# A change to a kernel

A Trainium2 kernel in raw Bass. Each change is traced through the code before it is run; then its result is given, and at the end why.

## The inputs

From the reference program:

~~~python
kernel_name = 'mk_xattn_ffn_d4_seqx_r8_94c0ba'
~~~

The reference program's inputs, by name, type and shape:

~~~text
x: float32 [32, 64, 128]
ctx_1024: float32 [32, 64, 128]
L0_xattn_ln1_g: float32 [128]
L0_xattn_ln1_b: float32 [128]
L0_xattn_ln2_g: float32 [128]
L0_xattn_ln2_b: float32 [128]
L0_xattn_Wq: float32 [128, 1024]
L0_xattn_Wkv: float32 [128, 2048]
L0_xattn_Wo: float32 [1024, 128]
L0_ffn_ln_gamma: float32 [128]
L0_ffn_ln_beta: float32 [128]
L0_ffn_fc1_q: int32 [128, 512]
L0_ffn_fc1_scales: float32 [1, 512]
L0_ffn_fc1_bias: float32 [512]
L0_ffn_fc2_q: int32 [512, 128]
L0_ffn_fc2_scales: float32 [4, 128]
L0_ffn_fc2_bias: float32 [128]
L1_xattn_Wq: float32 [128, 128]
L1_xattn_bq: float32 [128]
L1_xattn_Wk: float32 [128, 128]
L1_xattn_bk: float32 [128]
L1_xattn_Wv: float32 [128, 128]
L1_xattn_bv: float32 [128]
L1_xattn_Wo: float32 [128, 128]
L1_xattn_bo: float32 [128]
L1_ffn_w_r1: float32 [128, 32]
L1_ffn_b_r1: float32 [32]
L1_ffn_w_r2: float32 [32, 8]
L1_ffn_b_r2: float32 [8]
L1_ffn_w_h1: float32 [128, 32]
L1_ffn_b_h1: float32 [32]
L1_ffn_w_h2: float32 [32, 1]
L1_ffn_b_h2: float32 [1]
L1_ffn_expert_w1: float32 [8, 256, 64]
L1_ffn_expert_b1: float32 [8, 64]
L1_ffn_expert_w2: float32 [8, 64, 384]
L1_ffn_expert_b2: float32 [8, 384]
L1_ffn_w_s1: float32 [256, 64]
L1_ffn_b_s1: float32 [64]
L1_ffn_w_s2: float32 [64, 384]
L1_ffn_b_s2: float32 [384]
L1_ffn_shared_weight: float32 []
L1_ffn_w_f1: float32 [128, 256]
L1_ffn_b_f1: float32 [256]
L1_ffn_w_f2: float32 [256, 128]
L1_ffn_b_f2: float32 [128]
L1_ffn_integration_weight: float32 [128]
L1_ffn_mu: float32 [128]
L2_xattn_Wq: float32 [128, 128]
L2_xattn_bq: float32 [128]
L2_xattn_Wk: float32 [128, 128]
L2_xattn_bk: float32 [128]
L2_xattn_Wv: float32 [128, 128]
L2_xattn_bv: float32 [128]
L2_xattn_Wo: float32 [128, 128]
L2_xattn_bo: float32 [128]
L2_ffn_W_in: float32 [128, 512]
L2_ffn_b_in: float32 [512]
L2_ffn_W_out: float32 [512, 128]
L2_ffn_b_out: float32 [128]
L3_xattn_Wq: float32 [128, 128]
L3_xattn_bq: float32 [128]
L3_xattn_Wk: float32 [128, 128]
L3_xattn_bk: float32 [128]
L3_xattn_Wv: float32 [128, 128]
L3_xattn_bv: float32 [128]
L3_xattn_Wo: float32 [128, 128]
L3_xattn_bo: float32 [128]
L3_ffn_gate_w: float32 [8, 128]
L3_ffn_weight: float32 [8, 128, 128]
~~~

## The kernel

This version passes the check below. Parts that the changes do not touch are left out, as marked.

~~~python
from contextlib import ExitStack
import numpy as np
import concourse.bass as bass
from concourse import mybir
F32 = mybir.dt.float32
BF16 = mybir.dt.bfloat16
I32 = mybir.dt.int32
U32 = mybir.dt.uint32
ALU = mybir.AluOpType
ACT = mybir.ActivationFunctionType
AX = mybir.AxisListType
B, S, D = 32, 64, 128
P = 128
TILES = B * S // P
# ... lines 15 to 18 left out
H2 = 16
DH2 = D // H2
# ... lines 21 to 23 left out
E, HE = 8, 64
# ... lines 25 to 28 left out
    def __init__(self, n, pair=None):
        self.n, self.pair = n, pair
    def __sub__(self, k):
        return At(self.n - k, self.pair)
    def times(self, a, b=0):
        v = a * self.n + b
        return v if self.pair is None else self.pair * (2 * a) + v
    def valid(self, tiles):
        return 0 <= self.n < tiles
# ... lines 38 to 40 left out
    def plan(self, order, tiles, last):
        fills = Fills({job: b if isinstance(b, tuple) else (b, b) for job, b, _ in order})
        for step in range(tiles + last):
            for job, _, lag in order:
                if 0 <= step - lag < tiles:
                    k = fills.banks[job][(step - lag) % 2]
                    fills.at[job, step - lag] = self.count[k]
                    self.count[k] += 1
        fills.per_pair = [sum((b[0] == k) + (b[1] == k) for b in fills.banks.values()) for k in range(BANKS)]
        return fills
# ... lines 51 to 57 left out
        fills.per_pair = [self.count[k] - start[k] for k in range(BANKS)]
# ... lines 59 to 61 left out
class Fills:
    def __init__(self, banks):
        self.at, self.banks, self.per_pair = {}, banks, None
    def bank(self, job, t):
        return self.banks[job][t.n % 2]
    def before(self, job, t, more=0):
        v = self.at[job, t.n] + more
        return v if t.pair is None else t.pair * self.per_pair[self.bank(job, t)] + v
def run_steps(engine, tiles, last, body):
    lead = last + last % 2
    for n in range(lead):
        body(At(n))
    if tiles > lead:
        with engine.Fori(0, (tiles - lead) // 2) as pair:
            body(At(lead, pair))
            body(At(lead + 1, pair))
    for n in range(max(tiles, lead), tiles + last):
        body(At(n))
# ... lines 80 to 100 left out
CONST, NCONST = pack([("ident", P), ("two", HE), ("head", H2), ("half", 2), ("iota", E), ("m1", P),
                      ("m2", S), ("m3", S), ("sel", EC * P), ("selw", 2 * P)])
def build(nc, A, out, stop=99):
    banks = Banks()
    ctx = ExitStack()
    with ctx:
# ... lines 107 to 124 left out
        const = sb("const", [P, NCONST])
# ... lines 126 to 137 left out
        def mat(table, at, name):
            s, n = at[name]
            return table[:, s:s + n]
        ident = mat(const, CONST, "ident")
# ... lines 142 to 162 left out
        yln = sb("yln", [P, 2, NORMS, D])
# ... lines 164 to 176 left out
        def ps(k, n=512, m=0):
            return psum[:, k, m:m + n]
        full = [sem(f"bank_full{k}") for k in range(BANKS)]
        free = [sem(f"bank_free{k}") for k in range(BANKS)]
        def fill(pe, plan, job, t):
            pe.wait_ge(free[plan.bank(job, t)], plan.before(job, t, 1))
        def filled(eng, plan, job, t):
            eng.wait_ge(full[plan.bank(job, t)], plan.before(job, t, 1))
        def stored(eng, plan, job, t):
            eng.wait_ge(free[plan.bank(job, t)], plan.before(job, t, 2))
        pe_parts, act_parts, dve_parts, pool_parts, sp_parts = [], [], [], [], []
# ... lines 188 to 217 left out
        def pool_setup(pool):
            for k in range(BANKS):
                pool.memset(epsv[:, 0:1] if k % 2 == 0 else epsv[:, 1:2], EPS if k % 2 == 0 else -0.5) \
                    .then_inc(free[k], 1) if k < 2 else pool.sem_inc(free[k], 1)
# ... lines 222 to 251 left out
        def dve_setup(dve):
            have(dve, "const")
            nc.vector.tensor_copy(identb[:, :], ident)
            nc.vector.tensor_copy(m1b[:, :], mat(const, CONST, "m1"))
            for n in range(2):
                m = nc.vector.tensor_copy(m23b[:, n, :].rearrange("p (h k) -> p h k", k=S),
                                          mat(const, CONST, f"m{n + 2}").unsqueeze(1).to_broadcast((P, 8, S)))
            m.then_inc(consts_ready, 1)
            nc.vector.tensor_copy(selb[:, :, :], mat(const, CONST, "sel")[0:96, :])
# ... lines 261 to 266 left out
            nc.vector.tensor_scalar(f0hb[:, :], mat(rows, ROWS, "f0_b2"), 0.5, None, ALU.mult).then_inc(f0_int, 1)
            dve.wait_ge(f0_int, 2)
            nc.vector.scalar_tensor_tensor(out=f0w1[:, :], in0=f0w1[:, :], scalar=-128.0, in1=mat(rows, ROWS, "f0_s1"),
                                           op0=ALU.add, op1=ALU.mult).then_inc(f0w_ready, 1)
            nc.vector.tensor_scalar(f0w2[:, :, :], f0w2[:, :, :], -128.0, 0.5, ALU.add, ALU.mult).then_inc(f0_int, 1)
            dve.wait_ge(f0_int, 4)
            nc.vector.tensor_tensor(f0w2[:, :, :].rearrange("p c d -> p (c d)"), f0w2[:, :, :].rearrange("p c d -> p (c d)"),
                                    mat(rows, ROWS, "f0_s2"), ALU.mult).then_inc(f0w_ready, 1)
        def dve_setup2(dve):
# ... lines 276 to 281 left out
            nc.vector.tensor_scalar(dv("hba"), vec("b_s2", 0), 0.5, None, ALU.mult)
            nc.vector.tensor_scalar(dv("hbg"), vec("b_s2", 2), 0.5, None, ALU.mult)
            nc.vector.tensor_scalar(dv("hbh2"), vec("b_h2"), 0.5, None, ALU.mult)
            nc.vector.tensor_scalar(dv("hiw"), vec("iw"), 0.5, None, ALU.mult)
            dve.wait_ge(sw_tanh, 1)
            nc.vector.tensor_scalar(dv("omsw"), dv("tanh"), -0.5, 0.5, ALU.mult, ALU.add)
            nc.vector.tensor_scalar(dv("sw"), dv("tanh"), 0.5, 0.5, ALU.mult, ALU.add).then_inc(f1_derived_ready, 1)
            dve.wait_ge(loaded_be2, 48)
            link(nc.vector.tensor_copy(be2p[:, 0, :], be2[:, :]))
            link(nc.vector.tensor_tensor(be2[:, :], be2[:, :], be2p[:, 0, :], ALU.subtract))
            link(nc.vector.tensor_copy(be2p[:, 1, :], be2[:, :]))
            link(nc.vector.tensor_tensor(be2[:, :], be2[:, :], be2p[:, 1, :], ALU.subtract))
# ... lines 294 to 297 left out
        pe_parts.append(pe_setup)
        act_parts.append(act_setup)
        dve_parts.append(dve_setup)
        dve_parts.append(dve_setup2)
        pool_parts.append(pool_setup)
        class Norm:
# ... lines 304 to 317 left out
            def root(self, pool, t, base):
                u, n = t.n % 2, t.times(1, base + 1)
                pool.wait_ge(self.var_done, n)
                pool.tensor_tensor(ve[:, u, self.i:self.i + 1], mv[:, u, self.i, 1:2], epsv[:, 0:1], ALU.add) \
# ... lines 322 to 325 left out
            def apply(self, dve, src, t, base):
                u, n = t.n % 2, t.times(1, base + 1)
                dve.wait_ge(self.rstd_done, n)
                nc.vector.tensor_scalar(yln[:, u, self.i, :], src, mv[:, u, self.i, 0:1], rstd[:, u, self.i:self.i + 1],
                                        ALU.subtract, ALU.mult).then_inc(self.y_ready, 1)
        def carry(eng, name):
            eng.sem_inc(sem(f"{name}_carried"), 1)
# ... lines 333 to 339 left out
        def cols(table, t, n=P):
            return table[:, t.n * n:(t.n + 1) * n] if t.pair is None else table[:, bass.ds(t.times(n), n)]
        def xt(t):
            return cols(x_tok, t)
        class Tail:
            def __init__(self, plan, bias, double=False, affine=None, ready=None):
# ... lines 346 to 351 left out
                self.biasbase = 0 if self.prev is None else self.prev.biasbase + len(self.prev.bias) * TILES
                tails.append(self)
            def add(self, dve, t, job="out", scale=None):
                k = self.plan.bank(job, t)
                filled(dve, self.plan, job, t)
                if self.prev is not None and self.prev.bias:
                    n = len(self.prev.bias)
                    dve.wait_ge(bias_added, t.times(n, self.prev.biasbase + n))
                if scale is None:
                    nc.vector.tensor_tensor(xt(t), xt(t), ps(k, P), ALU.add).then_inc(free[k], 1)
                else:
                    nc.vector.scalar_tensor_tensor(out=xt(t), in0=ps(k, P), scalar=scale, in1=xt(t),
                                                   op0=ALU.mult, op1=ALU.add).then_inc(free[k], 1)
                stored(dve, self.plan, job, t)
                if not self.last:
                    normA.stats(dve, xt(t), t, self.base)
            last = False
            def root(self, pool, t):
                normA.root(pool, t, self.base)
            def turned(self, dve, t):
                if t.n >= 2:
                    filled(dve, self.plan, "lnt", t - 2)
            def apply(self, dve, t):
                if not self.double:
                    self.turned(dve, t)
                normA.apply(dve, xt(t), t, self.base)
            def add_bias(self, pool, t):
                n = len(self.bias)
                if n:
                    pool.wait_ge(normA.y_ready, t.times(1, self.base + 1))
                for k, b in enumerate(self.bias):
                    b = yln[:, t.n % 2, 0, :] if isinstance(b, str) else b
                    if k:
                        pool.wait_ge(bias_added, t.times(n, self.biasbase + k))
                    carry(pool, "pool")
                    pool.tensor_tensor(xt(t), xt(t), b, ALU.add).then_inc(bias_added, 1)
            def stats2(self, dve, t):
                dve.wait_ge(normA.y_ready, t.times(1, self.base + 1))
# ... lines 390 to 392 left out
            def apply2(self, dve, t):
                self.turned(dve, t)
                normB.apply(dve, yln[:, t.n % 2, 0, :], t, self.base2)
            def turn(self, pe, t):
                norm, base = (normB, self.base2) if self.double else (normA, self.base)
                k = self.plan.bank("lnt", t)
                fill(pe, self.plan, "lnt", t)
                pe.wait_ge(norm.y_ready, t.times(1, base + 1))
                nc.tensor.transpose(ps(k, P), yln[:, t.n % 2, norm.i, :], ident).then_inc(full[k], 1)
            def store(self, act, t):
                k = self.plan.bank("lnt", t)
                filled(act, self.plan, "lnt", t)
# ... lines 405 to 410 left out
                if self.ready is not None:
                    stored(act, self.plan, "lnt", t)
                    act.sem_inc(self.ready, 1)
        def lnT_of(eng, tail, t):
            if tail.ready is not None:
                eng.wait_ge(tail.ready, t.times(1, 1))
            else:
                stored(eng, tail.plan, "lnt", t)
        a0 = banks.plan([("s0a", 0, 3), ("s0b", 1, 3), ("s1a", 2, 3), ("s1b", 3, 3), ("out", 4, 4),
                         ("q0", 5, 2), ("q1", 6, 2), ("q2", 7, 2), ("q3", 4, 2), ("key", 5, 2),
                         ("lat", 7, 1), ("lnt", 6, 6),
# ... lines 422 to 438 left out
        def a0_pe(pe, step):
            t = step - 3
            if t.valid(TILES):
                u = t.n % 2
                for b in range(2):
                    for half in range(2):
                        job = f"s{b}{'ab'[half]}"
                        fill(pe, a0, job, t)
                        if b == 0 and half == 0:
                            for c in range(4):
                                stored(pe, a0, f"q{c}", t)
                        for j in range(4):
                            h = 8 * half + 2 * j
# ... lines 452 to 455 left out
            if t.valid(TILES):
                u = t.n % 2
                fill(pe, a0, "out", t)
# ... lines 459 to 464 left out
            if t.valid(TILES):
                u = t.n % 2
                stored(pe, a0, "lat", t)
                for c in range(4):
                    fill(pe, a0, f"q{c}", t)
                    for j in range(4):
                        m = nc.tensor.matmul(ps(a0.bank(f"q{c}", t), P, j * P), sclA[:, 4 * c + j, :], kvT[:, u, :, S:P],
                                             start=True, stop=True)
                    m.then_inc(full[a0.bank(f"q{c}", t)], 1)
                fill(pe, a0, "key", t)
                for b in range(2):
                    m = nc.tensor.transpose(ps(a0.bank("key", t), P, b * P), kvT[:, u, b, :], ident)
                m.then_inc(full[a0.bank("key", t)], 1)
            t = step - 1
            if t.valid(TILES):
                u = t.n % 2
                fill(pe, a0, "lat", t)
                pe.wait_ge(normC.y_ready, t.times(1, 1))
                nc.tensor.transpose(ps(a0.bank("lat", t), P), yln[:, u, normC.i, :], ident)
                pe.wait_ge(norm02.y_ready, t.times(1, 1))
                nc.tensor.transpose(ps(a0.bank("lat", t), P, P), yln[:, u, norm02.i, :], ident).then_inc(full[a0.bank("lat", t)], 1)
# ... lines 486 to 489 left out
            if t.valid(TILES):
                u = t.n % 2
                for b in range(2):
                    for half in range(2):
                        job = f"t{b}{'ab'[half]}"
                        fill(pe, a0, job, t)
                        pe.wait_ge(a0_probs, t.times(4, 2 * b + half + 1))
# ... lines 497 to 550 left out
        def a0_dve(dve, step):
            t = step - 3
            if t.valid(TILES):
                for b in range(2):
                    filled(dve, a0, f"s{b}a", t)
                    filled(dve, a0, f"s{b}b", t)
                    nc.vector.tensor_reduce(negmax0[:, b, :], psum[:, 2 * b:2 * b + 2, :].rearrange("p a (g k) -> p (a g) k", g=4),
                                            AX.X, ALU.max, negate=True).then_inc(a0_max, 1)
# ... lines 559 to 571 left out
            if t.valid(TILES):
                stored(dve, a0, "s0a", t)
                stored(dve, a0, "s0b", t)
                nc.vector.reciprocal(rsum0[:, 0, :], sum0[:, 0, :]).then_inc(a0_rsum, 1)
# ... lines 576 to 579 left out
            if t.valid(TILES):
                stored(dve, a0, "s1a", t)
                stored(dve, a0, "s1b", t)
                nc.vector.reciprocal(rsum0[:, 1, :], sum0[:, 1, :]).then_inc(a0_rsum, 1)
# ... lines 584 to 608 left out
        def a0_pool(pool, step):
# ... lines 610 to 619 left out
            for b in range(2):
                t = step - 3
                if t.valid(TILES):
                    pool.wait_ge(a0_rsum, t.times(2, b + 1))
                    for half in range(2):
                        g = slice(4 * half, 4 * half + 4)
                        pool.tensor_tensor(p0[:, b, g, :], e0[:, b, g, :], rsum0[:, b, g].unsqueeze(2).to_broadcast((P, 4, P)),
                                           ALU.mult).then_inc(a0_probs, 1)
# ... lines 628 to 701 left out
        def wgt(n, w):
            return mat(wa, WA, f"a{n}{w}")
        def a1_pe(pe, step):
# ... lines 705 to 719 left out
            if t.valid(TILES):
# ... lines 721 to 723 left out
                nc.tensor.matmul(ps(k, D), y1[:, u, :], wgt(1, "o"), start=True, stop=True).then_inc(full[k], 1)
            t = step
            if t.valid(TILES):
# ... lines 727 to 734 left out
                nc.tensor.matmul(ps(k, P), wgt(1, "q"), cols(lnT, t), start=True, stop=True).then_inc(full[k], 1)
                k = a1.bank("v", t)
                fill(pe, a1, "v", t)
                nc.tensor.matmul(ps(k, P), ctile[:, u, :], wgt(1, "v"), start=True, stop=True).then_inc(full[k], 1)
# ... lines 739 to 742 left out
            if t.valid(TILES):
# ... lines 744 to 746 left out
                nc.tensor.transpose(ps(k, P), p1[:, u, :], ident).then_inc(full[k], 1)
# ... lines 748 to 770 left out
        def a1_dve(dve, step):
            t = step - 1
            if t.valid(TILES):
                u, k = t.n % 2, a1.bank("s", t)
                filled(dve, a1, "s", t)
                nc.vector.tensor_reduce(sm1[:, u, 0:1], ps(k, P), AX.X, ALU.max, negate=True).then_inc(a1_max, 1)
            t = step - 2
            if t.valid(TILES):
                u, k = t.n % 2, a1.bank("att", t)
                filled(dve, a1, "att", t)
                nc.vector.scalar_tensor_tensor(out=y1[:, u, :], in0=ps(k, P), scalar=vec("a1_bv"), in1=cols(lnT, t),
                                               op0=ALU.add, op1=ALU.add).then_inc(free[k], 1)
# ... lines 783 to 788 left out
            if t.valid(TILES):
                u = t.n % 2
                stored(dve, a1, "s", t)
                nc.vector.reciprocal(sm1[:, u, 2:3], sm1[:, u, 1:2]).then_inc(a1_rsum, 1)
                dve.wait_ge(a1_rsum, t.times(1, 1))
                nc.vector.tensor_scalar(p1[:, u, :], e1[:, u, :], sm1[:, u, 2:3], None, ALU.mult).then_inc(a1_probs, 1)
# ... lines 795 to 863 left out
        def s1(name):
# ... lines 865 to 873 left out
        def tiles_ready(eng, tail, t):
            eng.wait_ge(free[tail.plan.banks["lnt"][0]], t.times(TC, tail.plan.at["lnt", 0] + TC + 1))
        def w1(name, a=0, b=None, rows_=P):
            s0, n = W1F[name]
# ... lines 878 to 946 left out
                                m = nc.tensor.matmul(ps(k), w1("e2", c * 384 + p * D, c * 384 + (p + 1) * D), f1_Hm[:, n, s, c, :],
                                                     start=False, stop=c == EC - 1)
# ... lines 949 to 1025 left out
        def f1_dve(dve, x, t, chain):
# ... lines 1027 to 1032 left out
            if x == "L":
# ... lines 1034 to 1043 left out
                nc.vector.tensor_tensor(f1_d[:, n, :], f1_m8[:, n, :, 1], f1_m8[:, n, :, 0], ALU.subtract).then_inc(f1_gap[n], 1)
# ... lines 1045 to 1054 left out
                for s, sign in ((0, -0.5), (1, 0.5)):
                    nc.vector.tensor_scalar(f1_w[:, n, :, s], f1_th[:, n, :], sign, 0.5, ALU.mult, ALU.add).then_inc(f1_weights[n], 1)
            if x[0] == "M":
                for s in range(2):
                    for c in range(EC):
# ... lines 1060 to 1063 left out
                        nc.vector.tensor_tensor(f1_Hm[:, n, s, c, :], f1_H[:, n, c, :], ps(k), ALU.mult).then_inc(free[k], 1)
            if x[0] == "C":
# ... lines 1066 to 1069 left out
                nc.vector.tensor_scalar(f1_N[n], f1_X[:, n, :], -1.0, vec("mu"), ALU.mult, ALU.add).then_inc(f1_err[n], 1)
# ... lines 1071 to 1076 left out
                if it:
                    v = f1_V[:, n, :].unsqueeze(1).to_broadcast((P, 3, C1))
                    link(nc.vector.scalar_tensor_tensor(out=f1_ta[n], in0=f1_ta[n], scalar=1.0, in1=v, op0=ALU.add, op1=ALU.mult))
# ... lines 1080 to 1082 left out
                if it:
                    link(nc.vector.scalar_tensor_tensor(out=f1_lb[:, n, :, :], in0=f1_ta[n], scalar=0.5, in1=f1_lb[:, n, :, :],
                                                        op0=ALU.mult, op1=ALU.add))
                link(nc.vector.tensor_tensor(f1_lb[:, n, :, :], f1_lb[:, n, :, :], f1_cw[:, n, :, :], ALU.mult))
                link(nc.vector.scalar_tensor_tensor(out=f1_tg[:, n, :, :], in0=f1_tg[:, n, :, :], scalar=1.0, in1=f1_lb[:, n, :, :],
                                                    op0=ALU.add, op1=ALU.mult))
                link(nc.vector.tensor_tensor(f1_tg[:, n, 0, :], f1_tg[:, n, 0, :], f1_tg[:, n, 1, :], ALU.add))
                link(nc.vector.tensor_tensor(f1_tg[:, n, 0, :], f1_tg[:, n, 0, :], f1_tg[:, n, 2, :], ALU.add))
                nc.vector.scalar_tensor_tensor(out=f1_N[n], in0=f1_tg[:, n, 0, :], scalar=0.05, in1=f1_X[:, n, :],
                                               op0=ALU.mult, op1=ALU.add).then_inc(f1_xnext[n], 1)
                if it == 0:
                    link(nc.vector.tensor_tensor(f1_V[:, n, :], f1_lb[:, n, 0, :], f1_lb[:, n, 1, :], ALU.add))
                    nc.vector.tensor_tensor(f1_V[:, n, :], f1_V[:, n, :], f1_lb[:, n, 2, :], ALU.add).then_inc(f1_v[n], 1)
            if x[0] == "G":
# ... lines 1097 to 1100 left out
                nc.vector.tensor_scalar(f1_lb[:, n, 1, :], ps(k), vec("b_f2"), dv("hiw"), ALU.add, ALU.mult).then_inc(free[k], 1)
                stored(dve, f1, f"f2{it}", t)
                stored(dve, f1, f"ha{it}", t)
                link(nc.vector.scalar_tensor_tensor(out=f1_lb[:, n, 1, :], in0=f1_lb[:, n, 0, :], scalar=1.0, in1=f1_lb[:, n, 1, :],
                                                    op0=ALU.add, op1=ALU.mult))
                nc.vector.tensor_tensor(f1_X[:, n, :], f1_X[:, n, :], f1_lb[:, n, 1, :], ALU.add).then_inc(f1_x[n], 1)
            if x == "Z":
                k = f1.bank("xo", t)
                filled(dve, f1, "xo", t)
                nc.vector.tensor_tensor(cols(x_tok, t, C1), cols(x_tok, t, C1), ps(k), ALU.add).then_inc(free[k], 1)
        def f1_pool(pool, x, t):
            n = t.n
            if x == "X":
                tiles_ready(pool, tail_a1, t)
                pool.tensor_copy(f1_X[:, n, :], cols(lnT, t, C1)).then_inc(f1_xin[n], 1)
            if x[0] == "C":
# ... lines 1117 to 1119 left out
                err = f1_N[n].unsqueeze(1).to_broadcast((P, 3, C1))
                pool.tensor_tensor(f1_lb[:, n, :, :], f1_lb[:, n, :, :], err, ALU.mult).then_inc(f1_betaerr[n], 1)
            if x == "Z":
                filled(pool, f1, "xo", t)
        def f1_run(engine, stage):
            with engine.Fori(0, PAIRS) as pair:
                chain = [0]
                for x, n in STAGES:
                    stage(x, At(n, pair), chain)
                assert chain[0] in (0, CHAIN), chain
        n1 = banks.plan([("lnt", 7, 1)], TILES, 1)
        tail_f1 = Tail(n1, [mat(rows, ROWS, "a2_bo")])
        def n1_dve(dve, step):
            t = step
            if t.valid(TILES):
# ... lines 1135 to 1137 left out
                tail_f1.apply(dve, t)
# ... lines 1139 to 1143 left out
        def f1_dve_setup(dve):
            dve.wait_ge(f1_derived_ready, 1)
            nc.vector.memset(f1_oh, 0.0)
            for n in range(2):
                nc.vector.tensor_scalar(f1_cw[:, n, 0, :], f1_cw[:, n, 0, :], 0.0, dv("sw"), ALU.mult, ALU.add)
# ... lines 1149 to 1151 left out
        pe_parts.append(f1_pe_first)
        pe_parts.append(lambda e: f1_run(e, lambda x, t, c: f1_pe(e, x, t)))
        act_parts.append(lambda e: e.wait_ge(f1_derived_ready, 1))
        act_parts.append(lambda e: e.preload_act_table(ACT.Gelu))
        act_parts.append(lambda e: f1_run(e, lambda x, t, c: f1_act(e, x, t)))
        dve_parts.append(f1_dve_setup)
        dve_parts.append(lambda e: f1_run(e, lambda x, t, c: f1_dve(e, x, t, c)))
        pool_parts.append(lambda e: f1_run(e, lambda x, t, c: f1_pool(e, x, t)))
        pe_parts.append(lambda e: run_steps(e, TILES, 1, lambda s: (s - 1).valid(TILES) and tail_f1.turn(e, s - 1)))
        act_parts.append(lambda e: run_steps(e, TILES, 1, lambda s: (s - 1).valid(TILES) and tail_f1.store(e, s - 1)))
        dve_parts.append(lambda e: run_steps(e, TILES, 1, lambda s: n1_dve(e, s)))
        pool_parts.append(lambda e: run_steps(e, TILES, 1, lambda s: n1_pool(e, s)))
        def f1_over(eng):
            for n in range(2):
                k = f1.banks["xo"][n]
                eng.wait_ge(free[k], f1.at["xo", n] + (PAIRS - 1) * f1.per_pair[k] + 2)
# ... lines 1168 to 1172 left out
        PAIR2 = H2 // 2
        used["n"] = 0
        qm = carve(2 * 2 * H2 * S).rearrange("p (u b h q) -> p u b h q", u=2, b=2, h=H2)
        Vx = carve(2 * 2 * D).rearrange("p (u b d) -> p u b d", u=2, b=2)
        q2 = carve(2 * P).rearrange("p (u q) -> p u q", u=2)
        kT2 = carve(2 * P).rearrange("p (u k) -> p u k", u=2)
        vT2 = carve(2 * 2 * P).rearrange("p (u b r k) -> p u b r k", u=2, b=2, r=2)
        e2 = carve(2 * 2 * PAIR2 * S).rearrange("p (u b g k) -> p u b g k", u=2, b=2, g=PAIR2)
        pT2 = carve(2 * 4 * P).rearrange("p (b j q) -> p b j q", b=2, j=4)
        o2 = carve(2 * 2 * D).rearrange("p (u b d) -> p u b d", u=2, b=2)
        oT2 = carve(P)
        max2 = carve(2 * PAIR2).rearrange("p (b g) -> p b g", b=2)
        sum2 = carve(2 * PAIR2).rearrange("p (b g) -> p b g", b=2)
# ... lines 1186 to 1193 stand in the diff
            def on_pe(pe, step):
                t = step - 4
                if t.valid(TILES):
                    k = a.bank("av", t)
                    fill(pe, a, "av", t)
                    stored(pe, a, "vt", t)
                    for b in range(2):
                        stored(pe, a, f"t{b}", t)
                        for j in range(4):
# ... lines 1203 to 1208 stand in the diff
                        k = a.bank(f"t{b}", t)
                        fill(pe, a, f"t{b}", t)
                        pe.wait_ge(exped, t.times(2, b + 1))
                        for j in range(4):
                            m = nc.tensor.transpose(ps(k, P, j * P), e2[:, t.n % 2, b, 2 * j:2 * j + 2, :].rearrange("p g k -> p (g k)"), ident)
                        m.then_inc(full[k], 1)
                t = step - 2
                if t.valid(TILES):
                    u = t.n % 2
                    for b in range(2):
                        k = a.bank(f"s{b}", t)
                        fill(pe, a, f"s{b}", t)
                        nc.tensor.matmul(ps(k), identb[:, :], m23b[:, n - 2, :], start=True, stop=False)
                        if b == 0:
                            pe.wait_ge(spread, t.times(1, 1))
                        for g in range(PAIR2):
# ... lines 1225 to 1236 stand in the diff
                    fill(pe, a, "cb", t)
# ... lines 1238 to 1250 stand in the diff
                    k = a.bank("qkv", t)
                    if t.n == 0:
                        have(pe, "cT")
                    fill(pe, a, "qkv", t)
                    nc.tensor.matmul(ps(k, P, P), wgt(n, "k"), cols(cT, t), start=True, stop=True)
# ... lines 1256 to 1262 stand in the diff
                t = step - 3
                if t.valid(TILES):
                    for b in range(2):
                        k = a.bank(f"t{b}", t)
                        filled(act, a, f"t{b}", t)
                        nc.scalar.activation(pT2[:, b, :, :], ps(k), ACT.Copy).then_inc(free[k], 1)
                t = step - 2
                if t.valid(TILES):
                    for b in range(2):
                        stored(act, a, f"s{b}", t)
                        nc.scalar.activation(e2[:, t.n % 2, b, :, :], e2[:, t.n % 2, b, :, :], ACT.Exp).then_inc(exped, 1)
                t = step - 5
                if t.valid(TILES):
                    k = a.bank("cb", t)
                    filled(act, a, "cb", t)
                    nc.scalar.activation(oT2, ps(k, P), ACT.Copy).then_inc(free[k], 1)
                t = step
                if t.valid(TILES):
                    u, k = t.n % 2, a.bank("qkv", t)
                    filled(act, a, "qkv", t)
                    nc.scalar.activation(q2[:, u, :], ps(k, P), ACT.Identity, bias=bqs[:, n - 1:n], scale=DH2 ** -0.5)
                    nc.scalar.activation(kT2[:, u, :], ps(k, P, P), ACT.Identity, bias=vec(f"a{n}_bk"))
# ... lines 1285 to 1338 stand in the diff
                    filled(dve, a, "vt", t)
                    if t.n == 0:
                        dve.wait_ge(cleared, 1)
                    for r in range(2):
                        rows_ = slice(r * S, (r + 1) * S)
# ... lines 1344 to 1352 stand in the diff
                    u = t.n % 2
                    stored(pool, a, "qkv", t)
                    if t.n >= 2:
                        filled(pool, a, "s1", t - 2)
                    pool.tensor_tensor(qm[:, u, :, :, :], q2[:, u, :].rearrange("p (b q) -> p b q", b=2).unsqueeze(2).to_broadcast((P, 2, H2, S)),
                                       mat(const, CONST, "head").unsqueeze(1).unsqueeze(3).to_broadcast((P, 2, H2, S)), ALU.mult) \
                        .then_inc(spread, 1)
                t = step - 6
                if t.valid(TILES):
                    tail.root(pool, t)
                    tail.add_bias(pool, t)
            def pool_clear(pool):
                if n == 2:
# ... lines 1366 to 1377 stand in the diff
        used["n"] = 0
        hid2 = carve(FC * B * S).rearrange("p (c t) -> p c t", c=FC)
        hq2 = carve(2 * FC * P).rearrange("p (u c t) -> p u c t", u=2, c=FC)
        hr2 = carve(2 * FC * P).rearrange("p (u c t) -> p u c t", u=2, c=FC)
        win2 = carve(F0)
        win2t = carve(F0).rearrange("p (c k) -> p c k", c=FC)
        wout2 = carve(F0).rearrange("p (c d) -> p c d", c=FC)
        small, n_small = pack([("win_inv", FC), ("win_scale", FC), ("wout_inv", FC), ("wout_scale", FC), ("gelu", FC),
                               ("x_max", 1), ("x_all", 1), ("x_scale", 1), ("x_inv", 1),
                               ("h_maxes", FC * CHUNKS), ("h_max", 1), ("h_all", 1), ("h_scale", 1), ("h_inv", 1)])
        small2 = sb("small2", [P, n_small])
        def sm(name, i=0, n=None):
            s0, w = small[name]
            return small2[:, s0 + i:s0 + (w if n is None else i + n)]
        f2s = banks.plan([("xmax", 1, 0), ("xall", 2, 0), ("wt", 0, 0)], 1, 0)
        f2h = banks.plan([(f"h{i}{c}", 4 * (i % 2) + c, 0) for i in range(CHUNKS) for c in range(FC)]
                         + [("hmax", 0, 0), ("hall", 1, 0)], 1, 0)
        f2 = banks.plan([("out", (2, 3), 1), ("lnt", 7, 2)], TILES, 2)
        tail_f2 = Tail(f2, [mat(rows, ROWS, "a3_bo")])
# ... lines 1397 to 1399 left out
        ones_row = mat(const, CONST, "selw")[0:1, 0:P]
        def f2_dve_first(dve):
# ... lines 1402 to 1406 left out
            def top(name, plan, job, done):
                k = plan.bank(job, T0)
                filled(dve, plan, job, T0)
                nc.vector.tensor_reduce(sm(name)[0:1, :], psum[0:1, k, 0:P], AX.X, ALU.max).then_inc(done, 1)
                dve.wait_ge(done, 1)
                dve.sem_inc(free[k], 1)
            def scale_of(name, plan, job):
# ... lines 1414 to 1416 left out
                dve.sem_inc(free[k], 1)
                link(nc.vector.reciprocal(sm(f"{name}_scale"), sm(f"{name}_all")))
                link(nc.vector.tensor_scalar(sm(f"{name}_scale"), sm(f"{name}_scale"), 32767.0, None, ALU.mult))
                link(nc.vector.tensor_scalar(sm(f"{name}_inv"), sm(f"{name}_all"), 1.0 / 32767.0, None, ALU.mult))
            have(dve, "w2f")
            for name, w, inv, scale in (("in", win2t, "win_inv", "win_scale"), ("out", wout2, "wout_inv", "wout_scale")):
                raw = mat(w2f, W2F, name).rearrange("p (c k) -> p c k", c=FC)
                link(nc.vector.tensor_reduce(sm(inv), raw, AX.X, ALU.max, apply_absolute_value=True))
                link(nc.vector.tensor_scalar(sm(inv), sm(inv), 1e-8, None, ALU.max))
                link(nc.vector.reciprocal(sm(scale), sm(inv)))
                link(nc.vector.tensor_scalar(sm(scale), sm(scale), 127.0, None, ALU.mult))
                link(nc.vector.tensor_scalar(sm(inv), sm(inv), 1.0 / 127.0, None, ALU.mult))
                link(nc.vector.tensor_tensor(w, raw, sm(scale).unsqueeze(2).to_broadcast((P, FC, D)), ALU.mult))
                link(nc.vector.tensor_scalar(w, w, MAGIC, None, ALU.add))
                m = nc.vector.tensor_scalar(w, w, MAGIC, 127.0, ALU.subtract, ALU.min)
# ... lines 1432 to 1435 left out
            nc.vector.tensor_tensor(wout2, wout2, sm("wout_inv").unsqueeze(2).to_broadcast((P, FC, D)), ALU.mult).then_inc(f2_wout, 1)
            stored(dve, tail_a2.plan, "lnt", At(TILES - 1))
            nc.vector.tensor_reduce(sm("x_max"), lnT[:, :], AX.X, ALU.max, apply_absolute_value=True).then_inc(f2_xmax, 1)
            top("x_max", f2s, "xmax", f2_xtop)
            scale_of("x", f2s, "xall")
            for i in range(CHUNKS):
                x = lnT[:, i * C1:(i + 1) * C1]
                link(nc.vector.tensor_scalar(x, x, sm("x_scale"), MAGIC, ALU.mult, ALU.add))
                nc.vector.tensor_scalar(x, x, MAGIC, 32767.0, ALU.subtract, ALU.min).then_inc(f2_xq, 1)
            nc.vector.tensor_scalar(sm("gelu"), sm("win_inv"), sm("x_inv"), None, ALU.mult).then_inc(f2_gelu, 1)
            for i in range(CHUNKS):
                for c in range(FC):
                    stored(dve, f2h, f"h{i}{c}", T0)
                m = nc.vector.tensor_reduce(sm("h_maxes", FC * i, FC), hid2[:, :, i * C1:(i + 1) * C1], AX.X, ALU.max,
                                            apply_absolute_value=True)
            link(m)
            nc.vector.tensor_reduce(sm("h_max"), sm("h_maxes"), AX.X, ALU.max).then_inc(f2_hmax, 1)
            top("h_max", f2h, "hmax", f2_htop)
            scale_of("h", f2h, "hall")
            dve.sem_inc(f2_hscale, 1)
        def f2_pe_first(pe):
            def all_largest(name, plan, own, top, job, job_all):
                pe.wait_ge(own, 1)
                fill(pe, plan, job, T0)
                nc.tensor.transpose(psum[0:1, plan.bank(job, T0), 0:P], sm(name), ident).then_inc(full[plan.bank(job, T0)], 1)
                pe.wait_ge(top, 1)
                fill(pe, plan, job_all, T0)
# ... lines 1463 to 1466 left out
            fill(pe, f2s, "wt", T0)
            for c in range(FC):
                m = nc.tensor.transpose(ps(0, P, c * P), win2t[:, c, :], ident)
            m.then_inc(full[0], 1)
            stored(pe, f2s, "wt", T0)
            for i in range(CHUNKS):
                pe.wait_ge(f2_xq, i + 1)
                for c in range(FC):
                    k = f2h.bank(f"h{i}{c}", T0)
                    fill(pe, f2h, f"h{i}{c}", T0)
# ... lines 1477 to 1490 left out
        def f2_pe(pe, step):
            t = step - 1
            if t.valid(TILES):
                k = f2.bank("out", t)
                fill(pe, f2, "out", t)
# ... lines 1496 to 1502 left out
        def f2_act(act, step):
            t = step
            if t.valid(TILES):
# ... lines 1506 to 1508 left out
                act.sem_inc(sem("act_carried"), 1)
# ... lines 1510 to 1513 left out
        def f2_dve(dve, step):
            t = step
            if t.valid(TILES):
# ... lines 1517 to 1519 left out
                nc.vector.tensor_scalar(hq2[:, t.n % 2, :, :], hr2[:, t.n % 2, :, :], MAGIC, 32767.0, ALU.subtract, ALU.min).then_inc(f2_hq, 1)
# ... lines 1521 to 1547 left out
        f3_step, f3_gap, f3_exp, f3_xs, f3_scaled, f3_half, f3_summed, f3_added = (
            sem(f"f3_{x}") for x in ("step", "gap", "exp", "xs", "scaled", "half", "summed", "added"))
# ... lines 1550 to 1559 left out
        def f3_dve_first(dve):
# ... lines 1561 to 1571 left out
            nc.vector.tensor_tensor(gap3, m3[:, :, 1], m3[:, :, 0], ALU.subtract).then_inc(f3_gap, 1)
# ... lines 1573 to 1594 left out
        def f3_act(act, step):
            t = step
            if t.valid(TILES):
                if t.n >= 2:
                    filled(act, f3, "pb", t - 2)
                act.sem_inc(sem("act_carried"), 1)
                nc.scalar.activation(xs3[:, t.n % 2, :], cols(lnT, t), ACT.Copy).then_inc(f3_xs, 1)
        def f3_dve(dve, step):
            t = step - 1
            if t.valid(TILES):
# ... lines 1605 to 1610 left out
                nc.vector.tensor_tensor(prod3[:, u, :, :], psum[:, 2 * u:2 * u + 2, :].rearrange("p a (e d) -> p (a e) d", d=D),
                                        w.unsqueeze(2).to_broadcast((P, E, D)), ALU.mult).then_inc(f3_scaled, 1)
                dve.wait_ge(f3_scaled, t.times(1, 1))
                dve.sem_inc(free[f3.bank("pa", t)], 1)
                dve.sem_inc(free[f3.bank("pb", t)], 1)
            t = step - 3
            if t.valid(TILES):
                dve.wait_ge(f3_summed, t.times(1, 1))
                nc.vector.tensor_tensor(xt(t), xt(t), y3[:, t.n % 2, :], ALU.add).then_inc(f3_added, 1)
        def f3_pool(pool, step):
            t = step - 2
            if t.valid(TILES):
# ... lines 1623 to 1625 left out
                pool.tensor_tensor(p[:, 0:512], p[:, 0:512], p[:, 512:1024], ALU.add).then_inc(f3_half, 1)
                pool.wait_ge(f3_half, t.times(2, 1))
                pool.tensor_tensor(p[:, 0:256], p[:, 0:256], p[:, 256:512], ALU.add).then_inc(f3_half, 1)
# ... lines 1629 to 1631 left out
                pool.tensor_tensor(y3[:, u, :], p[:, 0:128], p[:, 128:256], ALU.add).then_inc(f3_summed, 1)
# ... lines 1633 to 1681 left out
def _constants():
# ... lines 1683 to 1691 left out
    return _columns(CONST, NCONST, {
        "ident": np.eye(P), "two": (p[:, None] % S == np.arange(S)[None, :]), "head": (p[:, None] // DH2 == np.arange(H2)[None, :]),
        "half": (p[:, None] // S == np.arange(2)[None, :]), "iota": np.tile(np.arange(E), (P, 1)),
# ... lines 1695 to 1746 left out
~~~

## The check

Each version is built for the chip and then run in the instruction-level simulator with its race detector on. The run must end, and the outputs must be finite and agree with the reference within bounds. A version can fail by a data race, a semaphore race, a deadlock, NaN or inf, wrong values, a read of memory that it has not written, or a refusal by the build. The simulator fills memory that was never written with NaN and refuses most reads of bytes that still belong to an earlier tile.

## Change 1, to the kernel above

~~~diff
--- before.py
+++ after.py
@@ -1186,8 +1186,8 @@
         rsum2 = carve(2 * PAIR2).rearrange("p (b g) -> p b g", b=2)
         rsm2 = carve(2 * PAIR2 * 2).rearrange("p (g r) -> p g r", r=2)
         def attention(n, before, bias):
-            a = banks.plan([("av", 4, 4), ("t0", 2, 3), ("t1", 3, 3), ("s0", 0, 2), ("s1", 1, 2), ("out", 6, 6),
-                            ("cb", 5, 5), ("vt", 5, 2), ("qkv", 6, 0), ("lnt", 7, 7)], TILES, 7)
+            a = banks.plan([("av", 4, 4), ("vt", 5, 2), ("out", 6, 6), ("t0", 2, 3), ("t1", 3, 3), ("s0", 0, 2), ("s1", 1, 2),
+                            ("cb", 5, 5), ("qkv", 6, 0), ("lnt", 7, 8)], TILES, 8)
             tail = Tail(a, bias)
             cleared, spread, maxed, exped, summed, inverted, masked, scaled = (
                 sem(f"a{n}_{x}") for x in ("cleared", "spread", "max", "exp", "sum", "rsum", "masked", "scaled"))
@@ -1203,6 +1203,19 @@
                             m = nc.tensor.matmul(ps(k, 32, b * D + j * 32), pT2[:, b, j, :], Vx[:, t.n % 2, b, j * 32:(j + 1) * 32],
                                                  start=True, stop=True)
                     m.then_inc(full[k], 1)
+                t = step - 2
+                if t.valid(TILES):
+                    k = a.bank("vt", t)
+                    fill(pe, a, "vt", t)
+                    for b in range(2):
+                        m = nc.tensor.transpose(ps(k, D, b * D), vT2[:, t.n % 2, b, :, :].rearrange("p r k -> p (r k)"), ident)
+                    m.then_inc(full[k], 1)
+                t = step - 6
+                if t.valid(TILES):
+                    k = a.bank("out", t)
+                    fill(pe, a, "out", t)
+                    stored(pe, a, "cb", t)
+                    nc.tensor.matmul(ps(k, D), oT2, wgt(n, "o"), start=True, stop=True).then_inc(full[k], 1)
                 t = step - 3
                 if t.valid(TILES):
                     for b in range(2):
@@ -1225,12 +1238,6 @@
                             m = nc.tensor.matmul(ps(k, S, g * S), qm[:, u, b, 2 * g:2 * g + 2, :].rearrange("p h q -> p (h q)"),
                                                  kT2[:, u, b * S:(b + 1) * S], start=False, stop=g == PAIR2 - 1)
                         m.then_inc(full[k], 1)
-                t = step - 6
-                if t.valid(TILES):
-                    k = a.bank("out", t)
-                    fill(pe, a, "out", t)
-                    stored(pe, a, "cb", t)
-                    nc.tensor.matmul(ps(k, D), oT2, wgt(n, "o"), start=True, stop=True).then_inc(full[k], 1)
                 t = step - 5
                 if t.valid(TILES):
                     k = a.bank("cb", t)
@@ -1238,13 +1245,6 @@
                     pe.wait_ge(scaled, t.times(1, 1))
                     for b in range(2):
                         m = nc.tensor.matmul(ps(k, S, b * S), o2[:, t.n % 2, b, :], mat(const, CONST, "two"), start=True, stop=True)
-                    m.then_inc(full[k], 1)
-                t = step - 2
-                if t.valid(TILES):
-                    k = a.bank("vt", t)
-                    fill(pe, a, "vt", t)
-                    for b in range(2):
-                        m = nc.tensor.transpose(ps(k, D, b * D), vT2[:, t.n % 2, b, :, :].rearrange("p r k -> p (r k)"), ident)
                     m.then_inc(full[k], 1)
                 t = step
                 if t.valid(TILES):
@@ -1256,7 +1256,7 @@
                     nc.tensor.matmul(ps(k, P, 2 * P), wgt(n, "v"), cols(cT, t), start=True, stop=True)
                     lnT_of(pe, before, t)
                     nc.tensor.matmul(ps(k, P), wgt(n, "q"), cols(lnT, t), start=True, stop=True).then_inc(full[k], 1)
-                t = step - 7
+                t = step - 8
                 if t.valid(TILES):
                     tail.turn(pe, t)
             def on_act(act, step):
@@ -1285,54 +1285,13 @@
                     nc.scalar.activation(vT2[:, u, :, :, :],
                                          ps(k, P, 2 * P).rearrange("p (b k) -> p b k", b=2).unsqueeze(2).to_broadcast((P, 2, 2, S)),
                                          ACT.Identity, bias=vec(f"a{n}_bv")).then_inc(free[k], 1)
-                t = step - 7
+                t = step - 8
                 if t.valid(TILES):
                     tail.store(act, t)
             def on_dve(dve, step):
-                t = step - 3
-                if t.valid(TILES):
-                    dve.wait_ge(exped, t.times(2, 2))
-                    nc.vector.tensor_reduce(sum2, e2[:, t.n % 2, :, :, :], AX.X, ALU.add).then_inc(summed, 1)
-                t = step - 2
-                if t.valid(TILES):
-                    for b in range(2):
-                        k = a.bank(f"s{b}", t)
-                        filled(dve, a, f"s{b}", t)
-                        nc.vector.tensor_reduce(max2[:, b, :], ps(k).rearrange("p (g k) -> p g k", g=PAIR2), AX.X, ALU.max).then_inc(maxed, 1)
-                t = step - 3
-                if t.valid(TILES):
-                    dve.wait_ge(summed, t.times(1, 1))
-                    nc.vector.reciprocal(rsum2, sum2).then_inc(inverted, 1)
-                t = step - 2
-                if t.valid(TILES):
-                    for b in range(2):
-                        k = a.bank(f"s{b}", t)
-                        dve.wait_ge(maxed, t.times(2, b + 1))
-                        nc.vector.tensor_tensor(e2[:, t.n % 2, b, :, :], ps(k).rearrange("p (g k) -> p g k", g=PAIR2),
-                                                max2[:, b, :].unsqueeze(2).to_broadcast((P, PAIR2, S)), ALU.subtract) \
-                            .then_inc(free[k], 1)
-                t = step - 4
-                if t.valid(TILES):
-                    k = a.bank("av", t)
-                    filled(dve, a, "av", t)
-                    dve.wait_ge(masked, t.times(1, 1))
-                    nc.vector.tensor_tensor(o2[:, t.n % 2, :, :].rearrange("p b (h d) -> p (b h) d", d=DH2),
-                                            ps(k, 2 * D).rearrange("p (h d) -> p h d", d=DH2),
-                                            rsm2.rearrange("p g r -> p (g r)").unsqueeze(2).to_broadcast((P, 2 * H2, DH2)), ALU.mult) \
-                        .then_inc(free[k], 1)
-                t = step - 6
-                if t.valid(TILES):
-                    tail.add(dve, t)
-                t = step - 4
-                if t.valid(TILES):
-                    stored(dve, a, "av", t)
-                    dve.sem_inc(scaled, 1)
-                t = step - 3
-                if t.valid(TILES):
-                    dve.wait_ge(inverted, t.times(1, 1))
-                    nc.vector.tensor_tensor(rsm2, rsum2.rearrange("p b g -> p (b g)").unsqueeze(2).to_broadcast((P, 2 * PAIR2, 2)),
-                                            mat(const, CONST, "half").unsqueeze(1).to_broadcast((P, 2 * PAIR2, 2)), ALU.mult) \
-                        .then_inc(masked, 1)
+                t = step - 7
+                if t.valid(TILES):
+                    tail.apply(dve, t)
                 t = step - 2
                 if t.valid(TILES):
                     k = a.bank("vt", t)
@@ -1344,9 +1303,50 @@
                         m = nc.vector.tensor_copy(Vx[rows_, t.n % 2, :, :].rearrange("p b (j c) -> p b j c", c=32)[:, :, :, r * 16:(r + 1) * 16],
                                                   ps(k, 2 * D)[rows_, :].rearrange("p (b j c) -> p b j c", b=2, c=32)[:, :, :, r * 16:(r + 1) * 16])
                     m.then_inc(free[k], 1)
+                t = step - 3
+                if t.valid(TILES):
+                    dve.wait_ge(exped, t.times(2, 2))
+                    nc.vector.tensor_reduce(sum2, e2[:, t.n % 2, :, :, :], AX.X, ALU.add).then_inc(summed, 1)
+                t = step - 2
+                if t.valid(TILES):
+                    for b in range(2):
+                        k = a.bank(f"s{b}", t)
+                        filled(dve, a, f"s{b}", t)
+                        nc.vector.tensor_reduce(max2[:, b, :], ps(k).rearrange("p (g k) -> p g k", g=PAIR2), AX.X, ALU.max).then_inc(maxed, 1)
+                t = step - 3
+                if t.valid(TILES):
+                    dve.wait_ge(summed, t.times(1, 1))
+                    nc.vector.reciprocal(rsum2, sum2).then_inc(inverted, 1)
+                t = step - 2
+                if t.valid(TILES):
+                    for b in range(2):
+                        k = a.bank(f"s{b}", t)
+                        dve.wait_ge(maxed, t.times(2, b + 1))
+                        nc.vector.tensor_tensor(e2[:, t.n % 2, b, :, :], ps(k).rearrange("p (g k) -> p g k", g=PAIR2),
+                                                max2[:, b, :].unsqueeze(2).to_broadcast((P, PAIR2, S)), ALU.subtract) \
+                            .then_inc(free[k], 1)
+                t = step - 4
+                if t.valid(TILES):
+                    k = a.bank("av", t)
+                    filled(dve, a, "av", t)
+                    dve.wait_ge(masked, t.times(1, 1))
+                    nc.vector.tensor_tensor(o2[:, t.n % 2, :, :].rearrange("p b (h d) -> p (b h) d", d=DH2),
+                                            ps(k, 2 * D).rearrange("p (h d) -> p h d", d=DH2),
+                                            rsm2.rearrange("p g r -> p (g r)").unsqueeze(2).to_broadcast((P, 2 * H2, DH2)), ALU.mult) \
+                        .then_inc(free[k], 1)
                 t = step - 6
                 if t.valid(TILES):
-                    tail.apply(dve, t)
+                    tail.add(dve, t)
+                t = step - 4
+                if t.valid(TILES):
+                    stored(dve, a, "av", t)
+                    dve.sem_inc(scaled, 1)
+                t = step - 3
+                if t.valid(TILES):
+                    dve.wait_ge(inverted, t.times(1, 1))
+                    nc.vector.tensor_tensor(rsm2, rsum2.rearrange("p b g -> p (b g)").unsqueeze(2).to_broadcast((P, 2 * PAIR2, 2)),
+                                            mat(const, CONST, "half").unsqueeze(1).to_broadcast((P, 2 * PAIR2, 2)), ALU.mult) \
+                        .then_inc(masked, 1)
             def on_pool(pool, step):
                 t = step
                 if t.valid(TILES):
@@ -1366,12 +1366,12 @@
                     f1_over(pool)
                 pool.memset(Vx.rearrange("p u b d -> p (u b d)"), 0.0).then_inc(cleared, 1)
                 pool.wait_ge(cleared, 1)
-            pe_parts.append(lambda e: run_steps(e, TILES, 7, lambda s: on_pe(e, s)))
+            pe_parts.append(lambda e: run_steps(e, TILES, 8, lambda s: on_pe(e, s)))
             act_parts.append(lambda e: e.preload_act_table(ACT.Exp))
-            act_parts.append(lambda e: run_steps(e, TILES, 7, lambda s: on_act(e, s)))
-            dve_parts.append(lambda e: run_steps(e, TILES, 7, lambda s: on_dve(e, s)))
+            act_parts.append(lambda e: run_steps(e, TILES, 8, lambda s: on_act(e, s)))
+            dve_parts.append(lambda e: run_steps(e, TILES, 8, lambda s: on_dve(e, s)))
             pool_parts.append(pool_clear)
-            pool_parts.append(lambda e: run_steps(e, TILES, 7, lambda s: on_pool(e, s)))
+            pool_parts.append(lambda e: run_steps(e, TILES, 8, lambda s: on_pool(e, s)))
             return tail
         tail_a2 = attention(2, tail_f1, [mat(rows, ROWS, "f2_bo")])
         CHUNKS = B * S // C1
~~~

### Trace

1. The diff in order.
   - Plan: the bank 5 order becomes vt(2) then cb(5). The bank 6 order is out(6) then qkv(0). lnt on bank 7 moves from lag 7 to 8, and `last` becomes 8.
   - PE: vt transposes (vT2 to bank 5) and the out matmul (oT2 to bank 6) move up behind av. Their old copies go. `tail.turn` moves to step-8.
   - Activation: `tail.store` moves to step-8.
   - DVE: `tail.apply` moves from the end at step-6 to the front at step-7 (yln, mv, rstd, y_ready). The vt copy into Vx comes next, and the rest keeps its order.
   - All four `run_steps` calls take 8.

2. Do the planned counts match the PE's issue order? The PE now issues av, vt, out, t0/t1, s0/s1, cb, qkv, lnt. On bank 5 it issues vt(s-2) before cb(s-5), as the plan counts. On bank 6 it issues out(s-6) before qkv(s), again as planned. Banks 0 to 4 and 7 have one job each. `fills.at` therefore agrees with the code.

3. Can the earlier vt transpose read vT2 too soon? vt(t) runs at PE step t+2. In step t+1, filling bank 6 (`fill(pe, a, "qkv", t)`, or out where it is valid) waits for every earlier use of that bank, including the Activation's `.then_inc(free[k], 1)` on qkv(t). That increment is on the vT2 write itself. The later overwrite, qkv(t+2), waits for `filled(act, a, "qkv", t)` of PE step t+2, and that matmul follows the vt transposes. The Trainium skill's TensorE page says matmuls complete in program order, so both directions close.

4. Can the DVE overwrite Vx while av reads it? Vx(t) is written at step t+2 after `filled(dve, a, "vt", t)`. In PE step t+2, av(t-2), the reader of the same half, is issued ahead of vt(t). The full[5] increment sits on the last transpose, so av has completed. av(t) itself has `stored(pe, a, "vt", t)`. Closed.

5. Does moving out or vt create a cycle? At PE step s, out(s-6) needs qkv(s-1) freed and cb(s-6) stored, both Activation work of step s-1. vt(s-2) needs cb(s-6) freed, also step s-1. cb(s-5) needs `scaled` from DVE step s-1. DVE apply(s-7) needs the rstd from Pool step s-1, whose root needs var_done from DVE step s-1. Pool's add_bias(s-7) waits for y_ready from the start of DVE step s, and no printed wait of DVE step s-1 needs Pool work beyond it. No cycle appears.

6. Does the norm sequence survive? It was add(t), apply(t), add(t+1). Now apply(t) leads the next step, still before add(t+1). Each apply waits for rstd_done, and Pool's add_bias(t) waits for y_ready before it writes xt(t), so mv, rstd and x_tok keep their order. The internals of `stats` are left out.

7. What does `run_steps` generate? TILES is 32*64/128 = 16. With last 7, lead = 8; with last 8, lead = 8. The prologue is steps 0..7, the loop has 4 trips with bodies At(8, pair) and At(9, pair), and the epilogue is steps 16..23. For lag 8 the loop bodies give t.n = 0 and 1, both valid, so every tile is turned and stored. Times and counts carry the pair term.

8. What protects yln, which has two halves? `Tail(a, bias)` leaves double False, so apply calls `turned`: `if t.n >= 2: filled(dve, self.plan, "lnt", t - 2)`. That test is evaluated while building, on t.n without the pair term. Formerly the loop bodies had t.n = 8-6 = 2 and 9-6 = 3, so both emitted the wait. Now they have 8-7 = 1 and 9-7 = 2.
   - Body At(8, pair): t.n = 1, so no wait is emitted. It serves real tiles 1, 3, 5, 7 on trips 0, 1, 2, 3.
   - Body At(9, pair): t.n = 2, and the wait remains for tiles 2, 4, 6, 8.
   - Epilogue: t.n starts at 9, and the wait remains.
   Trip 0 (tile 1) needs none within this stage. Trips 1, 2 and 3 lose one that matters.

9. Is tile 3 ordered by something else? DVE step 10 starts with apply(3), which writes yln[:, 1, 0, :]. The reader of the old contents is turn(1), `nc.tensor.transpose(ps(k, P), yln[:, t.n % 2, norm.i, :], ident)`, the last work of PE step 9. The waits before apply(3):
   - DVE step 9 took vt(7), s0/s1(7), av(5) and `filled(dve, self.plan, "out", 3)`. All are PE work of step 9 issued ahead of turn(1), so their completion says nothing about it.
   - `dve.wait_ge(self.rstd_done, n)` goes back to Pool root(3). Pool had waited for qkv(9), s1(7) and the DVE's own var_done. PE qkv(9) also precedes turn(1) in step 9.
   - Activation store(1) waits on turn(1), but is last in Activation step 9. The exped and qkv increments seen so far come earlier. DVE step 10 has no PE or Activation wait before apply(3).
   No printed path runs from turn(1) to apply(3).

10. Does the reader's own wait help? turn(1) waits for y_ready of tile 1, which only orders it after apply(1). It gives no upper bound, and PE can still be on cb(4), qkv(9) or bank 7's fill while the DVE proceeds. The same gap recurs for apply(5) against turn(3) and apply(7) against turn(5), and attention(3) would share it.

11. Could the ordering come from apply being late, as when add and apply share a step? Placing apply after a `filled` on PE step 10 would imply turn(1) complete. Here apply is the very first DVE work of step 10, so that cover is absent.

12. Forecast: counts, bank reuse, Vx and vT2 hold, and no deadlock shows. The fault met first is an unordered DVE write against the TensorE read of yln[:, 1, 0, :] on loop trip 1. The detector should report it as a data race; wrong values would be the timing-dependent consequence. The only residual doubt is a wait inside the omitted `stats` lines.

Verdict before the run: it fails with a data race (chance of passing: 6 in 100).

### Result

The version failed with a data race.

~~~text
RaceCondition: Single-core race (core 0)
WRITE(yln) without proper synchronization with prior op READ(yln) which is PE instruction #2298, but this WRITE is only synchronized with PE instructions through #2297.
Prior Instruction I-2546 :  PE Matmult wait:S[norm_y]>=R[PE_tmp_2543] out=[dt.float32@psum_set+3584:[[4096, 128], [1, 128]]] in=[dt.float32@const_set:[[1242, 128], [1, 128]], dt.float32@yln_set+640:[[1280, 128], [1, 128]]] start_tensor_calc=True stop_tensor_calc=True is_transpose=True tile_size=(128, 128) tile_position=(0, 0)  update:S[bank_full7]++1
Current Instruction I-6710 : DVE TensorScalarPtr out=[dt.float32@yln_set+640:[[1280, 128], [1, 128]]] in=[dt.float32@x_tok_set:R[DVE_tmp_6717][[2048, 128], [1, 128]], dt.float32@mv_set+10:[[20, 128], [1, 1]], dt.float32@rstd_set+5:[[10, 128], [1, 1]]] op0=AluOpType.subtract reverse0=False op1=AluOpType.mult reverse1=False apply_transpose=False is_tensor_scalar_addr=False is_scalar_tensor_tensor=False is_tensor_tensor_scan=False negate_second_output=False  update:S[norm_y]++1
~~~

## Trying a fix

Step 8 found this: `turned` drops its wait in body At(8, pair), where t.n is 1. Step 9's pair is the message's: turn's transpose, PE #2298, reads yln_set+640, while the DVE's apply writes it covered only through #2297. Attention(3) shares the method.

~~~diff
--- before.py
+++ after.py
@@ -372,4 +372,7 @@
                 if t.n >= 2:
                     filled(dve, self.plan, "lnt", t - 2)
+                elif t.pair is not None:
+                    k = self.plan.bank("lnt", t)
+                    dve.wait_ge(full[k], self.plan.before("lnt", t, 1 - self.plan.per_pair[k]))
             def apply(self, dve, t):
                 if not self.double:
~~~

In body At(8, pair) the count is one pair back: start on trip 0, already reached in the earlier phase, then start + 2 on trip 1, which is turn(1). Apply(3) then follows that read. PE step 9 needs nothing from DVE step 10, so no cycle appears. Other tails may gain the wait where a loop body has t.n below 2; its count stays within earlier fills. Left-out lines remain the main doubt. Chance of passing: 90 in 100.

The patched version passed the check.

The run confirms that the wait on full[7] orders apply after the transpose two tiles earlier, and that the build and the detector accept the count, also in trip 0; the patched version was not run on a chip. The patch cures the fault and keeps the later apply. It gives up only an overlap that yln's two halves do not allow. What other tails gain rests partly on left-out lines.

## Why change 1 failed

A two-half buffer needs its reader's completion before each reuse, in every trip; a guard tested at build time on `t.n` without the pair term decides once for all trips. That comes from the code and the message. Before the change, apply's lag of 6 gave both loop bodies the wait. The Trainium skill's architecture page calls unsynchronised concurrent access a real hazard, so a chip could transpose partly overwritten data.

The trace in hindsight. Right, and by the real cause. Step 8 decided it by evaluating `t.n` per loop body; step 9 showed that nothing else orders turn(1) before apply(3).

One false statement, in step 10: "PE can still be on cb(4), qkv(9)". Step 9's own chain puts apply(3) after root(3), and Pool takes qkv(9) as stored before root(3); cb(4) is issued before qkv(9). Of PE step 9, only turn(1), with its waits, can be outstanding.

Step 5 leaves out that cb(s-5) also needs vt(s-2) freed by the DVE in step s; its listed dependencies are correct.

The failing run settles step 12's doubt about the omitted `stats` lines: they supply no ordering between turn(1) and apply(3). The patched version passed, so the check found no second fault behind the race, and the counts and the absence of a cycle that the trace argued for held in that run.

To carry over. When a stage's lag changes in a peeled loop, evaluate every build-time guard such as `t.n >= 2` for each loop body's new index, and check whether later trips lose a buffer-reuse wait that the first trip can do without.
